# A change to a kernel

A Trainium2 kernel in raw Bass. Each change is traced through the code before it is run; then its result is given, and at the end why.

## The inputs

From the reference program:

~~~python
kernel_name = 'mk_prb_d1_jaxref_r8_c2b5ee'
~~~

The reference program's inputs, by name, type and shape:

~~~text
L0_attn_x: float32 [16, 256, 128]
L0_attn_Wq: float32 [128, 128]
L0_attn_bq: float32 [128]
L0_attn_Wk: float32 [128, 128]
L0_attn_bk: float32 [128]
L0_attn_Wv: float32 [128, 128]
L0_attn_bv: float32 [128]
L0_attn_Wq2: float32 [128, 128]
L0_attn_bq2: float32 [128]
L0_attn_Wk2: float32 [128, 128]
L0_attn_bk2: float32 [128]
L0_attn_Wv2: float32 [128, 128]
L0_attn_bv2: float32 [128]
L0_attn_Wo: float32 [128, 128]
L0_attn_bo: float32 [128]
L0_attn_gamma: float32 [128]
L0_attn_beta: float32 [128]
L0_ffn_wg: float32 [64, 128]
L0_ffn_shared_w1: float32 [768, 128]
L0_ffn_shared_w2: float32 [128, 384]
L0_ffn_expert_w1: float32 [64, 768, 128]
L0_ffn_expert_w2: float32 [64, 128, 384]
~~~

## The kernel

This version passes the check below. Parts that the changes do not touch are left out, as marked.

~~~python
import concourse.bass as bass
from concourse import mybir
from contextlib import ExitStack
def since(count):
    return max(count, 0) if isinstance(count, int) else count
def moments(eng, s, t, mean, var, step, k, eps, done):
    ALU = mybir.AluOpType
    t0, t1, t2 = t[:, 0, :], t[:, 1, :], t[:, 2, :]
    eng.tensor_tensor(t0, s[:, :, 1], s[:, :, 4], ALU.add).then_inc(step, 1)
    eng.tensor_tensor(t1, s[:, :, 1], s[:, :, 4], ALU.subtract).then_inc(step, 1)
    eng.tensor_tensor(t2, s[:, :, 2], s[:, :, 5], ALU.add).then_inc(step, 1)
    eng.wait_ge(step, k + 3)
    eng.tensor_scalar(mean, t0, 0.5, None, ALU.mult).then_inc(step, 1)
    eng.scalar_tensor_tensor(t1, t1, 0.25, t1, ALU.mult, ALU.mult).then_inc(step, 1)
    eng.wait_ge(step, k + 5)
    eng.scalar_tensor_tensor(t2, t2, 1.0 / 128, t1, ALU.mult, ALU.add).then_inc(step, 1)
    eng.wait_ge(step, k + 6)
    eng.tensor_scalar(var, t2, eps, None, ALU.add).then_inc(done, 1)
def block_kernel(nc, x, wqT, wkT, wvT, wq2, wk2, wv2, wo, bq, bk, bv, bq2, bk2, bv2, bo, gamma, beta,
                 wgT, shared_w, expert_w, ident_d, upper_d, before_d, slot_d, cols_d, block4_d, jrow_d,
                 earlier_d, head_d, out):
    fp32, fp16, bf16, i32 = mybir.dt.float32, mybir.dt.float16, mybir.dt.bfloat16, mybir.dt.int32
    ALU, ACT, AX = mybir.AluOpType, mybir.ActivationFunctionType, mybir.AxisListType
    P = 128
    B, L, D = x.shape
    T = B * L
    NT = T // P
    TB = L // P
    E = wgT.shape[1]
    M = 4
    NG = E // M
    CAP, TOPK = 160, 8
    REST = CAP - P
    FC = expert_w.shape[2] // P // 3
    ROW = D + E
    H, DH = 16, D // 16
    NGP = NG + 2
    EPS_LN, EPS_ATT, EPS_QK = 1e-5, 1e-3, 1e-6
    F32_EPS = 1.1920929e-07
    NC_X = 4
    TC = NT // NC_X
    assert NG == B and M * NT == P and P + REST == CAP
    ctx = ExitStack()
    with ctx:
        def sb(name, shape, dt=fp32):
            return ctx.enter_context(nc.sbuf_tensor(name, shape, dt))
        def sem(name):
            return ctx.enter_context(nc.semaphore(name))
        def dram(name, shape, dt=fp32):
            return nc.dram_tensor(name, shape, dt, kind="Internal").ap()
        xng = dram("xng", [T + P, ROW])
        cum_d = dram("cum_d", [E, NT, P], fp16)
        acc = dram("acc", [T + P, D])
        ident = sb("ident", [P, P])
        upper_f, upper = sb("upper_f", [P, P]), sb("upper", [P, P], bf16)
        before_f, before = sb("before_f", [P, P]), sb("before", [P, P], fp16)
        slot_f, slot = sb("slot_f", [P, CAP]), sb("slot", [P, CAP], fp16)
        cols = sb("cols", [P, 8])
        block4 = sb("block4", [P, M])
        jrow = sb("jrow", [P, M + 1])
        earlier, head = sb("earlier", [P, P]), sb("head", [P, P])
        ones, half = sb("ones", [P, P]), sb("half", [P, 8])
# ... lines 63 to 97 left out
        ohr = sb("ohr", [P, M, REST], fp16)
        thr, cnt, tok, hit = (sb(n, [P, M + 1]) for n in ("thr", "cnt", "tok", "hit"))
        le = sb("le", [P, M + 1, P], fp16)
        v_all = sb("v_all", [P, NGP, M + 1])
        idx_all = sb("idx_all", [P, NGP, M + 1], i32)
        idx_g, idx_s = sb("idx_g", [P, M + 1], i32), sb("idx_s", [P, M + 1], i32)
        gath = sb("gath", [P, M + 1, ROW])
        ew = [sb(f"ew{m}", [P, 9 * P]) for m in range(M)]
        xe = sb("xe", [P, M, CAP])
        si, ac = sb("si", [P, 2, FC, CAP]), sb("ac", [P, 2, FC, CAP])
        wr_t, wrest = sb("wr_t", [P, M]), sb("wrest", [P, 1])
        ys = sb("ys", [P, M + 2, D])
        vrep, eq, dup_t = sb("vrep", [P, P]), sb("eq", [P, P]), sb("dup_t", [P, P])
        dup, first, vr = sb("dup", [P, 1]), sb("first", [P, 1]), sb("vr", [P, 1])
        u1, eu, f = (sb(n, [P, TB, 2 * D]) for n in ("u1", "eu", "f"))
        vT = sb("vT", [P, L])
        S_s, qk = sb("S_s", [P, D]), sb("qk", [P, TB, D])
# ... lines 115 to 118 left out
        bank = [ctx.enter_context(nc.psum_tensor(f"bank{i}", [P, 512], fp32)) for i in range(8)]
# ... lines 120 to 134 left out
        gate_c, wt_c, gw_ready, wrest_c = sem("gate_c"), sem("wt_c"), sem("gw_ready"), sem("wrest_c")
        h2_ready = sem("h2_ready")
        waited, waited_sp = sem("waited"), sem("waited_sp")
        gw_out = [sem(f"gw_out{s}") for s in range(2)]
        cump_ready, cum_ready = sem("cump_ready"), sem("cum_ready")
        cum_out = [sem(f"cum_out{s}") for s in range(2)]
        cum_in, tab_zero, cntf_done = sem("cum_in"), sem("tab_zero"), sem("cntf_done")
        base_mm, base_done, jb_done = sem("base_mm"), sem("base_done"), sem("jb_done")
        oh_ready, tab_mm, tab_step, idx_ready = (sem(n) for n in ("oh_ready", "tab_mm", "tab_step", "idx_ready"))
        idxg_c, idxs_c = sem("idxg_copied"), sem("idxs_copied")
        g_in = [sem(f"gathered{m}") for m in range(M + 1)]
        w_in = [sem(f"expert_in{m}") for m in range(M)]
        s_shw = sem("shared_in")
        xeP, xe_done, wrest_done = sem("xe_psum"), sem("xe_done"), sem("wrest_done")
        h_ready, si_ready, ac_ready, y_ready, y_used = (sem(n) for n in
            ("h_ready", "silu_ready", "act_ready", "y_ready", "y_used"))
        ys_ready, s_sc = sem("ys_ready"), [sem(f"scattered{m}") for m in range(M + 1)]
        vrep_ready, vrepT_ready, eq_step, idxs_ready, sum_mm, ysum_ready = (sem(n) for n in
            ("vrep_ready", "vrepT_ready", "eq_step", "idxrest_ready", "sum_mm", "ysum_ready"))
# ... lines 154 to 167 left out
        Y, R, X, A = (bank[3], bank[4]), bank[5], bank[6], bank[7]
        UNITS = M
        NCONST, NATT_IN, NZERO = 9, 17, 7
        ORDER_G = (M, 0, 1, 2, 3)
        def hview(u, which, n):
            return bank[(2 * u + 1 - which) % 3][:, 0:FC * n].rearrange("p (c n) -> p c n", c=FC)
# ... lines 174 to 210 left out
            def store_residual(a):
                sp.wait_ge(res_step, 5 * a + 5)
                sp.sem_inc(waited_sp, 1)
                sp.dma_start(res_st[a, :, :, :], x_sb[:, bass.ds(TB * a, TB), :]).then_inc(res_out, 16)
# ... lines 215 to 228 left out
            def loads(g):
                for m in range(M):
                    sp.wait_ge(y_ready, UNITS * g + 1 + m)
                    sp.sem_inc(waited_sp, 1)
                    sp.dma_start(ew[m][:, :], expert_w[M * g + M + m, :, :]).then_inc(w_in[m], 16)
# ... lines 234 to 237 left out
        def _(pool):
# ... lines 239 to 258 left out
            def attention_rstd(a):
                pool.wait_ge(v2_ready, a + 1)
                pool.tensor_tensor(m2[:, 5, :], m2[:, 4, :], half[:, 0:TB], ALU.pow).then_inc(r2_ready, 1)
# ... lines 262 to 277 left out
                pool.wait_ge(gw_out[s], 16 * B // 2)
            pool.wait_ge(zero_out, 16 * NZERO)
            added_to = (out, acc)
            def gather(g, m):
                pool.wait_ge(idx_ready, g + 1)
                pool.wait_ge(g_in[m], 16 * g)
                pool.sem_inc(waited, 1)
                pool.tensor_copy(idx_g[:, m:m + 1], idx_all[:, g, m:m + 1]).then_inc(idxg_c, 1)
                pool.wait_ge(idxg_c, (M + 1) * g + ORDER_G.index(m) + 1)
                pool.sem_inc(waited, 1)
                pool.indirect_dma_start(out=gath[:, m, :], out_offset=None, in_=xng,
                                        in_offset=bass.IndirectOffsetOnAxis(ap=idx_g[:, m:m + 1], axis=0)
                                        ).then_inc(g_in[m], 16)
            def scatter(g, m):
                prev = {0: 4, 1: 3, 2: 0, 3: 1, 4: 2}[m]
                pool.wait_ge(s_sc[prev], 16 * (g + (1 if prev < m else 0)))
                pool.wait_ge(s_sc[m], 16 * g)
                if m < M:
                    pool.sem_inc(waited, 1)
                    pool.tensor_copy(idx_s[:, m:m + 1], idx_all[:, g, m:m + 1]).then_inc(idxs_c, 1)
                    pool.wait_ge(idxs_c, M * g + m + 1)
                    pool.wait_ge(ys_ready, (M + 1) * g + m + 1)
                    src = ys[:, m, :]
                else:
                    pool.wait_ge(idxs_ready, g + 1)
                    pool.wait_ge(ysum_ready, g + 1)
                    src = ys[:, M + 1, :]
                pool.sem_inc(waited, 1)
                pool.indirect_dma_start(out=added_to[m % 2], out_offset=bass.IndirectOffsetOnAxis(ap=idx_s[:, m:m + 1], axis=0),
                                        in_=src, in_offset=None, compute_op=ALU.add).then_inc(s_sc[m], 16)
            def group(g, last):
                if not last:
                    pool.wait_ge(wrest_done, g + 1)
                    pool.wait_ge(xeP, (M + 1) * g + 2)
                    gather(g + 1, M)
                for m in range(M):
                    scatter(g, m)
                    if not last:
                        gather(g + 1, m)
                scatter(g, M)
            for m in ORDER_G:
                gather(0, m)
            pool.wait_ge(res_out, 16 * B)
            group(0, False)
            with pool.Fori(1, NG - 1) as g:
                group(g, False)
            group(NG - 1, True)
            for m in range(M + 1):
                pool.wait_ge(s_sc[m], 16 * NG)
            pool.dma_start(out[0:T, :].rearrange("(p r) d -> p (r d)", p=P), acc[0:T, :].rearrange("(p r) d -> p (r d)", p=P),
                           max_dma_last_dim=4096, accum_op=ALU.add).then_inc(out_sem, 16)
            pool.wait_ge(out_sem, 16)
        @block.scalar
        def _(act):
# ... lines 332 to 336 left out
            act.dma_start(out[T:T + P, :], zeros[:, 0:D]).then_inc(zero_out, 16)
            act.dma_start(xng[T:T + P, :], zeros[:, 0:ROW]).then_inc(zero_out, 16)
            def shared_silu(a, k):
                act.wait_ge(sh_h2, 2 * a + k + 1)
                act.activation(si[:, k, :, 0:P], hview(k, 1, P), ACT.Silu).then_inc(sh_si, 1)
            def step(b, s, attend):
                a = None if not attend else b - 1 if b is not None else B - 1
# ... lines 344 to 362 left out
                if b is not None:
                    act.wait_ge(cump_ready, b + 1)
                    act.wait_ge(cum_out[s], 16 * ((b - s) // 2 if isinstance(b, int) else ring_i))
                    act.activation(cum[:, s, :, :], RT[0:E, 0:L].rearrange("e (j t) -> e j t", j=TB),
                                   ACT.Copy).then_inc(cum_ready, 1)
                if attend:
                    act.wait_ge(oTp_ready, a + 1)
                    act.wait_ge(z_ready, a)
                    act.activation(oT_s[:, :], A1[:, 0:L], ACT.Copy).then_inc(oT_done, 1)
            step(0, 0, False)
            step(1, 1, True)
# ... lines 374 to 377 left out
            def silu(g, u):
                act.wait_ge(h2_ready, UNITS * g + u + 1)
                act.activation(si[:, u % 2, :, :], hview(u, 1, CAP), ACT.Silu).then_inc(si_ready, 1)
            def xe_copy(g, k):
                act.wait_ge(xeP, (M + 1) * g + max(k, 1) + 1)
                if k == 0:
                    act.wait_ge(h_ready, UNITS * g)
                    act.activation(xe[:, :, P:CAP], X[:, 0:P].rearrange("p (m r) -> p m r", m=M),
                                   ACT.Copy).then_inc(xe_done, 1)
                else:
                    r = 1 if k == 1 else 0
                    act.activation(xe[:, k - 1, 0:P], X[:, r * P:(r + 1) * P], ACT.Copy).then_inc(xe_done, 1)
            def group(g):
                xe_copy(g, 0)
                xe_copy(g, 1)
                silu(g, 0)
                xe_copy(g, 2)
                silu(g, 1)
                xe_copy(g, 3)
                silu(g, 2)
                xe_copy(g, 4)
                silu(g, 3)
            group(0)
            with act.Fori(1, NG) as g:
                group(g)
        @block.vector
        def _(dve):
            dve.memset(ones[:, :], 1.0).then_inc(set_done, 1)
            dve.memset(zeros[:, :], 0.0).then_inc(zdone, 1)
            for c in range(NC_X):
# ... lines 408 to 428 left out
            def shared_act(a, k):
                dve.wait_ge(sh_si, 2 * a + k + 1)
                dve.wait_ge(sh_h, 2 * a + k + 1)
                dve.wait_ge(sh_y, 2 * a)
                dve.tensor_tensor(ac[:, k, :, 0:P], si[:, k, :, 0:P], hview(k, 0, P), ALU.mult).then_inc(sh_ac, 1)
            def finish_scale(a):
                dve.wait_ge(v2_ready, a + 1)
                for j in range(TB):
                    dve.scalar_tensor_tensor(yg[:, j, :], y[:, j, :], m2[:, 3, j:j + 1], gamma_b[:, :], ALU.subtract, ALU.mult).then_inc(res_step, 1)
            def finish_rstd(a):
                dve.wait_ge(res_step, 5 * a + 2)
                dve.wait_ge(r2_ready, a + 1)
                for j in range(TB):
                    dve.tensor_scalar(yg[:, j, :], yg[:, j, :], m2[:, 5, j:j + 1], None, ALU.mult).then_inc(res_step, 1)
            def finish_add(a):
                xg = x_sb[:, bass.ds(TB * a, TB), :]
                dve.wait_ge(res_step, 5 * a + 4)
                dve.wait_ge(y_used, a + 1)
                dve.tensor_tensor(xg, xg, yg[:, :, :], ALU.add).then_inc(res_step, 1)
# ... lines 448 to 548 left out
            dve.wait_ge(base_mm, 1)
            dve.tensor_copy(base[:, :], bank[5][:, 0:NGP]).then_inc(base_done, 1)
            dve.wait_ge(cntf_done, 1)
            dve.tensor_tensor(nxt[:, :], bank[5][:, 0:NGP], cnt_f[:, :], ALU.add).then_inc(base_done, 1)
            dve.wait_ge(base_done, 2)
            for m in range(M):
                dve.tensor_scalar(jb[:, :, m, 1], base[:, :], block4[:, m:m + 1], None, ALU.mult).then_inc(jb_done, 1)
            dve.tensor_copy(jb[:, :, M, 1], base[:, :]).then_inc(jb_done, 1)
            dve.tensor_copy(jb[:, :, :, 0], jrow[:, :].unsqueeze(1).to_broadcast([P, NGP, M + 1])).then_inc(jb_done, 1)
            def table_hot(q):
                dve.wait_ge(tab_mm, q)
                dve.tensor_scalar(ge[:, :], slot[:, :], base[:, bass.ds(q, 1)], None, ALU.is_ge).then_inc(oh_ready, 1)
                dve.wait_ge(oh_ready, 3 * q + 1)
                dve.scalar_tensor_tensor(oh[:, :], slot[:, :], nxt[:, bass.ds(q, 1)], ge[:, :], ALU.is_lt, ALU.mult).then_inc(oh_ready, 1)
                dve.wait_ge(oh_ready, 3 * q + 2)
                dve.tensor_tensor(ohr[:, :, :], oh[:, P:CAP].unsqueeze(1).to_broadcast([P, M, REST]),
                                  block4[:, :].unsqueeze(2).to_broadcast([P, M, REST]), ALU.mult).then_inc(oh_ready, 1)
            def table_tokens(q):
                N = 8
                small = X[:, P:P + 10].rearrange("p (k a) -> p k a", a=2)
                dve.wait_ge(tab_mm, q + 1)
                dve.wait_ge(idx_ready, q)
                dve.tensor_tensor(thr[:, :], cols[:, 0:M + 1], small[:, :, 1], ALU.subtract).then_inc(tab_step, 1)
                dve.wait_ge(tab_step, N * q + 1)
                dve.tensor_tensor(le[:, 0:M, :], A[:, :].rearrange("p (m t) -> p m t", m=M),
                                  thr[:, 0:M].unsqueeze(2).to_broadcast([P, M, P]), ALU.is_le).then_inc(tab_step, 1)
                dve.tensor_scalar(le[:, M, :], X[:, 0:P], thr[:, M:M + 1], None, ALU.is_le).then_inc(tab_step, 1)
                dve.tensor_scalar(hit[:, :], small[:, :, 0], 0.0, None, ALU.is_gt).then_inc(tab_step, 1)
                dve.wait_ge(tab_step, N * q + 4)
                dve.tensor_reduce(cnt[:, :], le[:, :, :], AX.X, ALU.add).then_inc(tab_step, 1)
                dve.wait_ge(tab_step, N * q + 5)
                dve.scalar_tensor_tensor(tok[:, :], small[:, :, 0], float(P), cnt[:, :], ALU.mult, ALU.add).then_inc(tab_step, 1)
                dve.wait_ge(tab_step, N * q + 6)
                dve.scalar_tensor_tensor(tok[:, :], tok[:, :], cols[:, 6:7], hit[:, :], ALU.subtract, ALU.mult).then_inc(tab_step, 1)
                dve.wait_ge(tab_step, N * q + 7)
                dve.tensor_scalar(v_all[:, q, :], tok[:, :], cols[:, 5:6], None, ALU.add).then_inc(tab_step, 1)
                dve.wait_ge(tab_step, N * q + 8)
                dve.tensor_copy(idx_all[:, q, :], v_all[:, q, :]).then_inc(idx_ready, 1)
            def act_mul(g, u):
                dve.wait_ge(si_ready, UNITS * g + u + 1)
                dve.wait_ge(h_ready, UNITS * g + u + 1)
                dve.wait_ge(y_ready, UNITS * g + max(u - 1, 0))
                dve.tensor_tensor(ac[:, u % 2, :, :], si[:, u % 2, :, :], hview(u, 0, CAP), ALU.mult).then_inc(ac_ready, 1)
            def y_copy(g, m):
                dve.wait_ge(y_ready, UNITS * g + 1 + m)
                dve.wait_ge(s_sc[m], 16 * g)
                r = m % 2
                dve.tensor_scalar(ys[:, m, :], Y[r][:, 0:P], gath[:, m, bass.ds(D + M * g + m, 1)],
                                  None, ALU.mult).then_inc(ys_ready, 1)
            def group(g):
                dve.wait_ge(idx_ready, g + 1)
                dve.tensor_scalar(vrep[:, :], ones[:, :], v_all[:, g, M:M + 1], None, ALU.mult).then_inc(vrep_ready, 1)
                dve.wait_ge(g_in[M], 16 * g + 16)
                dve.tensor_tensor(wr_t[:, :], gath[:, M, bass.ds(D + M * g, M)], block4[:, :], ALU.mult).then_inc(wrest_c, 1)
                dve.wait_ge(wrest_c, g + 1)
                dve.tensor_reduce(wrest[:, :], wr_t[:, :], AX.X, ALU.add).then_inc(wrest_done, 1)
                dve.wait_ge(vrepT_ready, g + 1)
                dve.wait_ge(sum_mm, g)
                dve.tensor_scalar(eq[:, :], R[:, 0:P], v_all[:, g, M:M + 1], None, ALU.is_equal).then_inc(eq_step, 1)
                table_hot(g + 2)
                act_mul(g, 0)
                dve.wait_ge(eq_step, 5 * g + 1)
                dve.tensor_tensor(dup_t[:, :], eq[:, :], earlier[:, :], ALU.mult).then_inc(eq_step, 1)
                dve.wait_ge(eq_step, 5 * g + 2)
                dve.tensor_reduce(dup[:, :], dup_t[:, :], AX.X, ALU.add).then_inc(eq_step, 1)
                dve.wait_ge(eq_step, 5 * g + 3)
                dve.tensor_scalar(first[:, :], dup[:, :], 0.5, None, ALU.is_lt).then_inc(eq_step, 1)
                act_mul(g, 1)
                y_copy(g, 0)
                dve.wait_ge(eq_step, 5 * g + 4)
                dve.scalar_tensor_tensor(vr[:, :], v_all[:, g, M:M + 1], cols[:, 5:6], first[:, :], ALU.subtract, ALU.mult).then_inc(eq_step, 1)
                act_mul(g, 2)
                y_copy(g, 1)
                dve.wait_ge(eq_step, 5 * g + 5)
                dve.wait_ge(s_sc[M], 16 * g)
                dve.tensor_scalar(idx_s[:, M:M + 1], vr[:, :], cols[:, 5:6], None, ALU.add).then_inc(idxs_ready, 1)
                act_mul(g, 3)
                y_copy(g, 2)
                table_tokens(g + 2)
                y_copy(g, 3)
                dve.wait_ge(wrest_done, g + 1)
                dve.tensor_scalar(ys[:, M, :], R[:, 0:P], wrest[:, 0:1], None, ALU.mult).then_inc(ys_ready, 1)
                dve.wait_ge(sum_mm, g + 1)
                dve.wait_ge(s_sc[M], 16 * g)
                dve.tensor_copy(ys[:, M + 1, :], R[:, 0:P]).then_inc(ysum_ready, 1)
            for q in range(2):
                table_hot(q)
                dve.wait_ge(jb_done, M + 2)
                table_tokens(q)
            group(0)
            with dve.Fori(1, NG) as g:
                group(g)
        @block.tensor
        def _(pe):
            pe.wait_ge(s_w, 16 * NATT_IN)
# ... lines 644 to 650 left out
            def shared_up(a, k, sa):
                for half_ in (1, 0):
                    pe.wait_ge(sh_ac, 2 * a)
                    pe.wait_ge(sh_si, 2 * a + (k if half_ == 0 else 0))
                    for c in range(FC):
                        w = shw[:, (half_ * FC + c) * P:(half_ * FC + c + 1) * P]
                        last = pe.matmul(hview(k, half_, P)[:, c, :], w, xT[:, sa, k * P:(k + 1) * P], start=True, stop=True)
                    last.then_inc(sh_h2 if half_ else sh_h, 1)
            def shared_down(a, k):
                pe.wait_ge(sh_ac, 2 * a + k + 1)
                pe.wait_ge(y_used, a)
                for c in range(FC):
                    last = pe.matmul(YS[:, k * P:(k + 1) * P], ac[:, k, c, 0:P], shw[:, (2 * FC + c) * P:(2 * FC + c + 1) * P],
                                     start=(c == 0), stop=(c == FC - 1))
                last.then_inc(sh_y, 1)
# ... lines 666 to 725 left out
            pe.wait_ge(cum_in, 16 * 2 * M)
            pe.matmul(bank[5][:, 0:NGP], before[:, :], cumL[:, :, P - 1], start=True, stop=True).then_inc(base_mm, 1)
            def table(q):
                pe.wait_ge(oh_ready, 3 * q + 3)
                pe.matmul(A[:, :], oh[:, 0:P], cumR[:, q, :, :].rearrange("p m t -> p (m t)"), start=True, stop=True)
                pe.matmul(X[:, P:P + 8], oh[:, 0:P], jb[:, q, 0:M, :].rearrange("p m a -> p (m a)"), start=True, stop=True)
                pe.matmul(X[:, 0:P], ohr[:, :, :].rearrange("p m r -> p (m r)"), cumL[:, q, :], start=True, stop=True)
                pe.matmul(X[:, P + 8:P + 10], ohr[:, :, :].rearrange("p m r -> p (m r)"), jb[:, q, M, :], start=True, stop=True).then_inc(tab_mm, 1)
            def up(g, u):
                pe.wait_ge(ac_ready, UNITS * g + max(u - 1, 0))
                pe.wait_ge(xe_done, (M + 1) * g + u + 2)
                pe.wait_ge(w_in[u], 16 * g + 16)
                for half_ in (1, 0):
                    if half_ == 0:
                        pe.wait_ge(si_ready, UNITS * g + u)
                    for c in range(FC):
                        k = half_ * FC + c
                        last = pe.matmul(hview(u, half_, CAP)[:, c, :], ew[u][:, k * P:(k + 1) * P], xe[:, u, :], start=True, stop=True)
                    last.then_inc(h2_ready if half_ else h_ready, 1)
            def down(g, m):
                r = m % 2
                pe.wait_ge(ac_ready, UNITS * g + m + 1)
                pe.wait_ge(ys_ready, (M + 1) * g + max(m - 1, 0))
                for c in range(FC):
                    pe.matmul(Y[r][:, 0:P], ac[:, r, c, 0:P], ew[m][:, (6 + c) * P:(7 + c) * P],
                              start=(c == 0), stop=(c == FC - 1))
                pe.wait_ge(eq_step, 5 * g + 1)
                for c in range(FC):
                    last = pe.matmul(R[32 * m:32 * m + 32, 0:P], ac[:, r, c, P:CAP], ew[m][:, (6 + c) * P:(7 + c) * P],
                                     start=(c == 0), stop=(c == FC - 1))
                last.then_inc(y_ready, 1)
            def rows_T(g, k):
                if k == 1:
                    pe.wait_ge(g_in[M], 16 * g + 16)
                    pe.wait_ge(g_in[0], 16 * g + 16)
                    pe.transpose(X[:, 0:P], gath[:, M, 0:D], ident[:, :])
                    pe.transpose(X[:, P:2 * P], gath[:, 0, 0:D], ident[:, :]).then_inc(xeP, 2)
                else:
                    pe.wait_ge(g_in[k - 1], 16 * g + 16)
                    pe.wait_ge(xe_done, (M + 1) * g + k)
                    pe.transpose(X[:, 0:P], gath[:, k - 1, 0:D], ident[:, :]).then_inc(xeP, 1)
            def group(g):
                pe.wait_ge(idx_ready, g + 2)
                rows_T(g, 1)
                pe.wait_ge(vrep_ready, g + 1)
                pe.wait_ge(ysum_ready, g)
                pe.transpose(R[:, 0:P], vrep[:, :], ident[:, :]).then_inc(vrepT_ready, 1)
                up(g, 0)
                rows_T(g, 2)
                up(g, 1)
                down(g, 0)
                rows_T(g, 3)
                up(g, 2)
                down(g, 1)
                rows_T(g, 4)
                up(g, 3)
                down(g, 2)
                pe.wait_ge(xe_done, (M + 1) * (g + 1))
                table(g + 2)
                down(g, 3)
                pe.wait_ge(ys_ready, (M + 1) * g + M + 1)
                pe.matmul(R[:, 0:P], eq[:, :], ys[:, M, :], start=True, stop=True).then_inc(sum_mm, 1)
            pe.wait_ge(jb_done, M + 2)
            table(0)
            pe.wait_ge(idx_ready, 1)
            table(1)
            group(0)
            with pe.Fori(1, NG) as g:
                group(g)
_VECTORS = ['bq', 'bk', 'bv', 'bq2', 'bk2', 'bv2', 'bo', 'gamma', 'beta']
def kernel(**inputs):
    import numpy as _np
    import concourse.bacc as _bacc
    from concourse import mybir as _mybir
    from concourse.bass_utils import run_bass_kernel_spmd as _run
    a = {n: _np.asarray(v) for n, v in inputs.items()}
    P, M = 128, 4
    x = a['L0_attn_x']
    B, L, D = x.shape
    NT = B * L // P
    def packed(w1, w2):
        up = _np.swapaxes(w1, -1, -2)
        down = _np.swapaxes(w2, -1, -2)
        c = down.shape[-2] // P
        down = down.reshape(down.shape[:-2] + (c, P, D))
        down = _np.swapaxes(down, -3, -2).reshape(down.shape[:-3] + (P, c * D))
        return _np.concatenate([up, down], axis=-1)
    arrays = {'x': x}
    for n in ('Wq', 'Wk', 'Wv'):
        arrays[n + 'T'] = a['L0_attn_' + n].T
    for n in ('Wq2', 'Wk2', 'Wv2', 'Wo'):
        arrays[n] = a['L0_attn_' + n]
    for n in _VECTORS:
        arrays[n] = a['L0_attn_' + n]
    arrays['wgT'] = a['L0_ffn_wg'].T
    arrays['shared_w'] = packed(a['L0_ffn_shared_w1'], a['L0_ffn_shared_w2'])
    arrays['expert_w'] = packed(a['L0_ffn_expert_w1'], a['L0_ffn_expert_w2'])
    p = _np.arange(P)
    row, col = p[:, None], p[None, :]
    rest = P + p % 32
    cols = _np.stack([p, p, p, p, rest, B * L + p, B * L + p + P, -_np.ones(P)], axis=1)
    block4 = (row // 32 == _np.arange(M)[None, :])
    jrow = _np.concatenate([block4 * (row % 32 + 1), row % 32 + 1], axis=1)
    constants = {
        'ident': row == col,
        'upper': row <= col,
        'before': (row // 32 == col // 32) & (row < col),
        'slots': _np.broadcast_to(_np.arange(160)[None, :], (P, 160)),
        'cols': cols,
        'block4': block4,
        'jrow': jrow,
        'earlier': col < row,
        'head': row // 8 == col // 8,
    }
    for n, v in constants.items():
        arrays['c_' + n] = v.astype(_np.float32)
    nc = _bacc.Bacc("TRN2", target_bir_lowering=False, num_devices=1)
    given, args = {}, []
    for n, v in arrays.items():
        v = _np.ascontiguousarray(v)
        given[f"in_{n}"] = v
        args.append(nc.dram_tensor(f"in_{n}", v.shape, _mybir.dt.from_np(v.dtype), kind="ExternalInput").ap())
    args.append(nc.dram_tensor("out_0", (B * L + P, D), _mybir.dt.float32, kind="ExternalOutput").ap())
    block_kernel(nc, *args)
    r = _run(nc, [given], core_ids=[0])
    return r.results[0]["out_0"][:B * L].reshape(B, L, D)
~~~

## The check

Each version is built for the chip and then run in the instruction-level simulator with its race detector on. The run must end, and the outputs must be finite and agree with the reference within bounds. A version can fail by a data race, a semaphore race, a deadlock, NaN or inf, wrong values, a read of memory that it has not written, or a refusal by the build. The simulator fills memory that was never written with NaN and refuses most reads of bytes that still belong to an earlier tile.

## Change 1, to the kernel above

~~~diff
--- before.py
+++ after.py
@@ -34,7 +34,7 @@
     FC = expert_w.shape[2] // P // 3
     ROW = D + E
     H, DH = 16, D // 16
-    NGP = NG + 2
+    NGP = NG + 1
     EPS_LN, EPS_ATT, EPS_QK = 1e-5, 1e-3, 1e-6
     F32_EPS = 1.1920929e-07
     NC_X = 4
@@ -98,17 +98,17 @@
         ohr = sb("ohr", [P, M, REST], fp16)
         thr, cnt, tok, hit = (sb(n, [P, M + 1]) for n in ("thr", "cnt", "tok", "hit"))
         le = sb("le", [P, M + 1, P], fp16)
+        nar = sb("nar", [P, P + 2 * (M + 1)])
         v_all = sb("v_all", [P, NGP, M + 1])
-        idx_all = sb("idx_all", [P, NGP, M + 1], i32)
-        idx_g, idx_s = sb("idx_g", [P, M + 1], i32), sb("idx_s", [P, M + 1], i32)
-        gath = sb("gath", [P, M + 1, ROW])
+        idx_g, idx_s = sb("idx_g", [P, 2, M + 1], i32), sb("idx_s", [P, 2, M + 1], i32)
+        gath = sb("gath", [P, 2, M + 1, ROW])
         ew = [sb(f"ew{m}", [P, 9 * P]) for m in range(M)]
-        xe = sb("xe", [P, M, CAP])
+        xe = sb("xe", [P, 2, M, CAP])
         si, ac = sb("si", [P, 2, FC, CAP]), sb("ac", [P, 2, FC, CAP])
-        wr_t, wrest = sb("wr_t", [P, M]), sb("wrest", [P, 1])
+        wr_t, wrest = sb("wr_t", [P, M]), sb("wrest", [P, 2])
         ys = sb("ys", [P, M + 2, D])
-        vrep, eq, dup_t = sb("vrep", [P, P]), sb("eq", [P, P]), sb("dup_t", [P, P])
-        dup, first, vr = sb("dup", [P, 1]), sb("first", [P, 1]), sb("vr", [P, 1])
+        vrep, eq, dup_t = sb("vrep", [P, P]), sb("eq", [P, 2, P]), sb("dup_t", [P, P])
+        dup, first_, vr = sb("dup", [P, 1]), sb("first", [P, 1]), sb("vr", [P, 1])
         u1, eu, f = (sb(n, [P, TB, 2 * D]) for n in ("u1", "eu", "f"))
         vT = sb("vT", [P, L])
         S_s, qk = sb("S_s", [P, D]), sb("qk", [P, TB, D])
@@ -141,7 +141,7 @@
         cum_in, tab_zero, cntf_done = sem("cum_in"), sem("tab_zero"), sem("cntf_done")
         base_mm, base_done, jb_done = sem("base_mm"), sem("base_done"), sem("jb_done")
         oh_ready, tab_mm, tab_step, idx_ready = (sem(n) for n in ("oh_ready", "tab_mm", "tab_step", "idx_ready"))
-        idxg_c, idxs_c = sem("idxg_copied"), sem("idxs_copied")
+        idxs_c, nar_done, rest_done = sem("idxs_copied"), sem("narrow_copied"), sem("rest_scaled")
         g_in = [sem(f"gathered{m}") for m in range(M + 1)]
         w_in = [sem(f"expert_in{m}") for m in range(M)]
         s_shw = sem("shared_in")
@@ -278,50 +278,59 @@
                 pool.wait_ge(gw_out[s], 16 * B // 2)
             pool.wait_ge(zero_out, 16 * NZERO)
             added_to = (out, acc)
-            def gather(g, m):
-                pool.wait_ge(idx_ready, g + 1)
-                pool.wait_ge(g_in[m], 16 * g)
-                pool.sem_inc(waited, 1)
-                pool.tensor_copy(idx_g[:, m:m + 1], idx_all[:, g, m:m + 1]).then_inc(idxg_c, 1)
-                pool.wait_ge(idxg_c, (M + 1) * g + ORDER_G.index(m) + 1)
-                pool.sem_inc(waited, 1)
-                pool.indirect_dma_start(out=gath[:, m, :], out_offset=None, in_=xng,
-                                        in_offset=bass.IndirectOffsetOnAxis(ap=idx_g[:, m:m + 1], axis=0)
+            def gather(g, p, m):
+                pool.indirect_dma_start(out=gath[:, p, m, :], out_offset=None, in_=xng,
+                                        in_offset=bass.IndirectOffsetOnAxis(ap=idx_g[:, p, m:m + 1], axis=0)
                                         ).then_inc(g_in[m], 16)
-            def scatter(g, m):
-                prev = {0: 4, 1: 3, 2: 0, 3: 1, 4: 2}[m]
-                pool.wait_ge(s_sc[prev], 16 * (g + (1 if prev < m else 0)))
-                pool.wait_ge(s_sc[m], 16 * g)
+            def scatter(g, p, m):
+                prev = {0: 3, 1: M, 2: 0, 3: 1, M: 2}[m]
+                pool.wait_ge(s_sc[prev], 16 * (g + (1 if m >= 2 else 0)))
                 if m < M:
-                    pool.sem_inc(waited, 1)
-                    pool.tensor_copy(idx_s[:, m:m + 1], idx_all[:, g, m:m + 1]).then_inc(idxs_c, 1)
-                    pool.wait_ge(idxs_c, M * g + m + 1)
-                    pool.wait_ge(ys_ready, (M + 1) * g + m + 1)
+                    pool.wait_ge(idxs_c, g + 1)
+                    pool.wait_ge(ys_ready, M * g + m + 1)
                     src = ys[:, m, :]
                 else:
                     pool.wait_ge(idxs_ready, g + 1)
                     pool.wait_ge(ysum_ready, g + 1)
                     src = ys[:, M + 1, :]
                 pool.sem_inc(waited, 1)
-                pool.indirect_dma_start(out=added_to[m % 2], out_offset=bass.IndirectOffsetOnAxis(ap=idx_s[:, m:m + 1], axis=0),
+                pool.indirect_dma_start(out=added_to[(p + m) % 2],
+                                        out_offset=bass.IndirectOffsetOnAxis(ap=idx_s[:, p, m:m + 1], axis=0),
                                         in_=src, in_offset=None, compute_op=ALU.add).then_inc(s_sc[m], 16)
-            def group(g, last):
-                if not last:
-                    pool.wait_ge(wrest_done, g + 1)
-                    pool.wait_ge(xeP, (M + 1) * g + 2)
-                    gather(g + 1, M)
-                for m in range(M):
-                    scatter(g, m)
-                    if not last:
-                        gather(g + 1, m)
-                scatter(g, M)
+            def group(g, p, first, last):
+                if not first:
+                    scatter(g - 1, 1 - p, 2)
+                if not last:
+                    pool.wait_ge(idx_ready, g + 2)
+                    if not first:
+                        pool.wait_ge(wrest_done, g)
+                        pool.wait_ge(xeP, (M + 1) * g)
+                    pool.sem_inc(waited, 1)
+                    gather(g + 1, 1 - p, M)
+                    gather(g + 1, 1 - p, 0)
+                if not first:
+                    scatter(g - 1, 1 - p, 3)
+                if not last:
+                    gather(g + 1, 1 - p, 1)
+                if not first:
+                    scatter(g - 1, 1 - p, M)
+                if not last:
+                    gather(g + 1, 1 - p, 2)
+                scatter(g, p, 0)
+                if not last:
+                    gather(g + 1, 1 - p, 3)
+                scatter(g, p, 1)
+            pool.wait_ge(idx_ready, 1)
             for m in ORDER_G:
-                gather(0, m)
+                gather(0, 0, m)
             pool.wait_ge(res_out, 16 * B)
-            group(0, False)
-            with pool.Fori(1, NG - 1) as g:
-                group(g, False)
-            group(NG - 1, True)
+            group(0, 0, True, False)
+            with pool.Fori(0, NG // 2 - 1) as i:
+                group(2 * i + 1, 1, False, False)
+                group(2 * i + 2, 0, False, False)
+            group(NG - 1, 1, False, True)
+            for m in (2, 3, M):
+                scatter(NG - 1, 1, m)
             for m in range(M + 1):
                 pool.wait_ge(s_sc[m], 16 * NG)
             pool.dma_start(out[0:T, :].rearrange("(p r) d -> p (r d)", p=P), acc[0:T, :].rearrange("(p r) d -> p (r d)", p=P),
@@ -378,28 +387,67 @@
             def silu(g, u):
                 act.wait_ge(h2_ready, UNITS * g + u + 1)
                 act.activation(si[:, u % 2, :, :], hview(u, 1, CAP), ACT.Silu).then_inc(si_ready, 1)
-            def xe_copy(g, k):
-                act.wait_ge(xeP, (M + 1) * g + max(k, 1) + 1)
+            def xe_copy(g, p, k):
                 if k == 0:
-                    act.wait_ge(h_ready, UNITS * g)
-                    act.activation(xe[:, :, P:CAP], X[:, 0:P].rearrange("p (m r) -> p m r", m=M),
+                    act.wait_ge(xeP, (M + 1) * g + 2)
+                    act.activation(xe[:, p, :, P:CAP], X[:, 0:P].rearrange("p (m r) -> p m r", m=M),
                                    ACT.Copy).then_inc(xe_done, 1)
                 else:
+                    act.wait_ge(xeP, (M + 1) * g + k + 1)
                     r = 1 if k == 1 else 0
-                    act.activation(xe[:, k - 1, 0:P], X[:, r * P:(r + 1) * P], ACT.Copy).then_inc(xe_done, 1)
-            def group(g):
-                xe_copy(g, 0)
-                xe_copy(g, 1)
+                    act.activation(xe[:, p, k - 1, 0:P], X[:, r * P:(r + 1) * P], ACT.Copy).then_inc(xe_done, 1)
+            def y_copy(g, p, m):
+                act.wait_ge(y_ready, UNITS * g + 1 + m)
+                act.wait_ge(s_sc[m], 16 * g)
+                act.activation(ys[:, m, :], Y[m % 2][:, 0:P], ACT.Copy,
+                               scale=gath[:, p, m, bass.ds(D + M * g + m, 1)]).then_inc(ys_ready, 1)
+            def narrow_copy(q):
+                act.wait_ge(tab_mm, q + 1)
+                act.wait_ge(idx_ready, q)
+                act.activation(nar[:, :], X[:, 0:P + 2 * (M + 1)], ACT.Copy).then_inc(nar_done, 1)
+            def rest_copy(g, p):
+                act.wait_ge(wrest_done, g + 1)
+                act.wait_ge(y_ready, UNITS * (g + 1))
+                act.activation(ys[:, M, :], R[:, 0:P], ACT.Copy, scale=wrest[:, p:p + 1]).then_inc(rest_done, 1)
+            def sum_copy(g):
+                act.wait_ge(sum_mm, g + 1)
+                act.wait_ge(s_sc[M], 16 * g)
+                act.activation(ys[:, M + 1, :], A[:, 0:P], ACT.Copy).then_inc(ysum_ready, 1)
+            def group(g, p, first, last):
+                if not first:
+                    y_copy(g - 1, 1 - p, 2)
                 silu(g, 0)
-                xe_copy(g, 2)
+                xe_copy(g, p, 2)
+                if not first:
+                    y_copy(g - 1, 1 - p, 3)
+                    rest_copy(g - 1, 1 - p)
                 silu(g, 1)
-                xe_copy(g, 3)
+                xe_copy(g, p, 3)
+                if not first:
+                    sum_copy(g - 1)
+                y_copy(g, p, 0)
                 silu(g, 2)
-                xe_copy(g, 4)
+                xe_copy(g, p, 4)
+                y_copy(g, p, 1)
+                if not last:
+                    narrow_copy(g + 2)
                 silu(g, 3)
-            group(0)
-            with act.Fori(1, NG) as g:
-                group(g)
+                if not last:
+                    xe_copy(g + 1, 1 - p, 0)
+                    xe_copy(g + 1, 1 - p, 1)
+            narrow_copy(0)
+            narrow_copy(1)
+            xe_copy(0, 0, 0)
+            xe_copy(0, 0, 1)
+            group(0, 0, True, False)
+            with act.Fori(0, NG // 2 - 1) as i:
+                group(2 * i + 1, 1, False, False)
+                group(2 * i + 2, 0, False, False)
+            group(NG - 1, 1, False, True)
+            y_copy(NG - 1, 1, 2)
+            y_copy(NG - 1, 1, 3)
+            rest_copy(NG - 1, 1)
+            sum_copy(NG - 1)
         @block.vector
         def _(dve):
             dve.memset(ones[:, :], 1.0).then_inc(set_done, 1)
@@ -563,17 +611,17 @@
                 dve.wait_ge(oh_ready, 3 * q + 2)
                 dve.tensor_tensor(ohr[:, :, :], oh[:, P:CAP].unsqueeze(1).to_broadcast([P, M, REST]),
                                   block4[:, :].unsqueeze(2).to_broadcast([P, M, REST]), ALU.mult).then_inc(oh_ready, 1)
-            def table_tokens(q):
-                N = 8
-                small = X[:, P:P + 10].rearrange("p (k a) -> p k a", a=2)
-                dve.wait_ge(tab_mm, q + 1)
-                dve.wait_ge(idx_ready, q)
+            small = nar[:, P:P + 2 * (M + 1)].rearrange("p (k a) -> p k a", a=2)
+            N = 8
+            def table_compare(q):
+                dve.wait_ge(nar_done, q + 1)
                 dve.tensor_tensor(thr[:, :], cols[:, 0:M + 1], small[:, :, 1], ALU.subtract).then_inc(tab_step, 1)
                 dve.wait_ge(tab_step, N * q + 1)
                 dve.tensor_tensor(le[:, 0:M, :], A[:, :].rearrange("p (m t) -> p m t", m=M),
                                   thr[:, 0:M].unsqueeze(2).to_broadcast([P, M, P]), ALU.is_le).then_inc(tab_step, 1)
-                dve.tensor_scalar(le[:, M, :], X[:, 0:P], thr[:, M:M + 1], None, ALU.is_le).then_inc(tab_step, 1)
+                dve.tensor_scalar(le[:, M, :], nar[:, 0:P], thr[:, M:M + 1], None, ALU.is_le).then_inc(tab_step, 1)
                 dve.tensor_scalar(hit[:, :], small[:, :, 0], 0.0, None, ALU.is_gt).then_inc(tab_step, 1)
+            def table_tokens(q, p):
                 dve.wait_ge(tab_step, N * q + 4)
                 dve.tensor_reduce(cnt[:, :], le[:, :, :], AX.X, ALU.add).then_inc(tab_step, 1)
                 dve.wait_ge(tab_step, N * q + 5)
@@ -582,62 +630,61 @@
                 dve.scalar_tensor_tensor(tok[:, :], tok[:, :], cols[:, 6:7], hit[:, :], ALU.subtract, ALU.mult).then_inc(tab_step, 1)
                 dve.wait_ge(tab_step, N * q + 7)
                 dve.tensor_scalar(v_all[:, q, :], tok[:, :], cols[:, 5:6], None, ALU.add).then_inc(tab_step, 1)
-                dve.wait_ge(tab_step, N * q + 8)
-                dve.tensor_copy(idx_all[:, q, :], v_all[:, q, :]).then_inc(idx_ready, 1)
+                dve.tensor_scalar(idx_g[:, p, :], tok[:, :], cols[:, 5:6], None, ALU.add).then_inc(idx_ready, 1)
             def act_mul(g, u):
                 dve.wait_ge(si_ready, UNITS * g + u + 1)
                 dve.wait_ge(h_ready, UNITS * g + u + 1)
-                dve.wait_ge(y_ready, UNITS * g + max(u - 1, 0))
+                dve.wait_ge(y_ready, since(UNITS * g + u - 1))
                 dve.tensor_tensor(ac[:, u % 2, :, :], si[:, u % 2, :, :], hview(u, 0, CAP), ALU.mult).then_inc(ac_ready, 1)
-            def y_copy(g, m):
-                dve.wait_ge(y_ready, UNITS * g + 1 + m)
-                dve.wait_ge(s_sc[m], 16 * g)
-                r = m % 2
-                dve.tensor_scalar(ys[:, m, :], Y[r][:, 0:P], gath[:, m, bass.ds(D + M * g + m, 1)],
-                                  None, ALU.mult).then_inc(ys_ready, 1)
-            def group(g):
+            def group(g, p, first, last):
+                vM = v_all[:, g, M:M + 1]
                 dve.wait_ge(idx_ready, g + 1)
-                dve.tensor_scalar(vrep[:, :], ones[:, :], v_all[:, g, M:M + 1], None, ALU.mult).then_inc(vrep_ready, 1)
-                dve.wait_ge(g_in[M], 16 * g + 16)
-                dve.tensor_tensor(wr_t[:, :], gath[:, M, bass.ds(D + M * g, M)], block4[:, :], ALU.mult).then_inc(wrest_c, 1)
+                if not first:
+                    act_mul(g - 1, 3)
+                if not last:
+                    table_tokens(g + 1, 1 - p)
+                dve.wait_ge(vrepT_ready, g)
+                dve.tensor_scalar(vrep[:, :], ones[:, :], vM, None, ALU.mult).then_inc(vrep_ready, 1)
+                dve.wait_ge(vrepT_ready, g + 1)
+                dve.wait_ge(sum_mm, since(g - 1))
+                dve.tensor_scalar(eq[:, p, :], A[:, 0:P], vM, None, ALU.is_equal).then_inc(eq_step, 1)
+                act_mul(g, 0)
+                if not first:
+                    dve.wait_ge(s_sc[3], 16 * (g - 1))
+                    dve.wait_ge(s_sc[M], 16 * (g - 1))
+                dve.tensor_copy(idx_s[:, p, 0:M], idx_g[:, p, 0:M]).then_inc(idxs_c, 1)
+                dve.tensor_tensor(wr_t[:, :], gath[:, p, M, bass.ds(D + M * g, M)], block4[:, :], ALU.mult).then_inc(wrest_c, 1)
                 dve.wait_ge(wrest_c, g + 1)
-                dve.tensor_reduce(wrest[:, :], wr_t[:, :], AX.X, ALU.add).then_inc(wrest_done, 1)
-                dve.wait_ge(vrepT_ready, g + 1)
-                dve.wait_ge(sum_mm, g)
-                dve.tensor_scalar(eq[:, :], R[:, 0:P], v_all[:, g, M:M + 1], None, ALU.is_equal).then_inc(eq_step, 1)
-                table_hot(g + 2)
-                act_mul(g, 0)
+                dve.wait_ge(rest_done, since(g - 1))
+                dve.tensor_reduce(wrest[:, p:p + 1], wr_t[:, :], AX.X, ALU.add).then_inc(wrest_done, 1)
+                if not last:
+                    table_hot(g + 2)
+                act_mul(g, 1)
                 dve.wait_ge(eq_step, 5 * g + 1)
-                dve.tensor_tensor(dup_t[:, :], eq[:, :], earlier[:, :], ALU.mult).then_inc(eq_step, 1)
+                dve.tensor_tensor(dup_t[:, :], eq[:, p, :], earlier[:, :], ALU.mult).then_inc(eq_step, 1)
                 dve.wait_ge(eq_step, 5 * g + 2)
                 dve.tensor_reduce(dup[:, :], dup_t[:, :], AX.X, ALU.add).then_inc(eq_step, 1)
                 dve.wait_ge(eq_step, 5 * g + 3)
-                dve.tensor_scalar(first[:, :], dup[:, :], 0.5, None, ALU.is_lt).then_inc(eq_step, 1)
-                act_mul(g, 1)
-                y_copy(g, 0)
+                dve.tensor_scalar(first_[:, :], dup[:, :], 0.5, None, ALU.is_lt).then_inc(eq_step, 1)
                 dve.wait_ge(eq_step, 5 * g + 4)
-                dve.scalar_tensor_tensor(vr[:, :], v_all[:, g, M:M + 1], cols[:, 5:6], first[:, :], ALU.subtract, ALU.mult).then_inc(eq_step, 1)
+                dve.scalar_tensor_tensor(vr[:, :], vM, cols[:, 5:6], first_[:, :], ALU.subtract, ALU.mult).then_inc(eq_step, 1)
+                dve.wait_ge(eq_step, 5 * g + 5)
+                dve.tensor_scalar(idx_s[:, p, M:M + 1], vr[:, :], cols[:, 5:6], None, ALU.add).then_inc(idxs_ready, 1)
                 act_mul(g, 2)
-                y_copy(g, 1)
-                dve.wait_ge(eq_step, 5 * g + 5)
-                dve.wait_ge(s_sc[M], 16 * g)
-                dve.tensor_scalar(idx_s[:, M:M + 1], vr[:, :], cols[:, 5:6], None, ALU.add).then_inc(idxs_ready, 1)
-                act_mul(g, 3)
-                y_copy(g, 2)
-                table_tokens(g + 2)
-                y_copy(g, 3)
-                dve.wait_ge(wrest_done, g + 1)
-                dve.tensor_scalar(ys[:, M, :], R[:, 0:P], wrest[:, 0:1], None, ALU.mult).then_inc(ys_ready, 1)
-                dve.wait_ge(sum_mm, g + 1)
-                dve.wait_ge(s_sc[M], 16 * g)
-                dve.tensor_copy(ys[:, M + 1, :], R[:, 0:P]).then_inc(ysum_ready, 1)
-            for q in range(2):
-                table_hot(q)
-                dve.wait_ge(jb_done, M + 2)
-                table_tokens(q)
-            group(0)
-            with dve.Fori(1, NG) as g:
-                group(g)
+                if not last:
+                    table_compare(g + 2)
+            table_hot(0)
+            dve.wait_ge(jb_done, M + 2)
+            table_compare(0)
+            table_tokens(0, 0)
+            table_hot(1)
+            table_compare(1)
+            group(0, 0, True, False)
+            with dve.Fori(0, NG // 2 - 1) as i:
+                group(2 * i + 1, 1, False, False)
+                group(2 * i + 2, 0, False, False)
+            group(NG - 1, 1, False, True)
+            act_mul(NG - 1, 3)
         @block.tensor
         def _(pe):
             pe.wait_ge(s_w, 16 * NATT_IN)
@@ -731,67 +778,84 @@
                 pe.matmul(X[:, P:P + 8], oh[:, 0:P], jb[:, q, 0:M, :].rearrange("p m a -> p (m a)"), start=True, stop=True)
                 pe.matmul(X[:, 0:P], ohr[:, :, :].rearrange("p m r -> p (m r)"), cumL[:, q, :], start=True, stop=True)
                 pe.matmul(X[:, P + 8:P + 10], ohr[:, :, :].rearrange("p m r -> p (m r)"), jb[:, q, M, :], start=True, stop=True).then_inc(tab_mm, 1)
-            def up(g, u):
-                pe.wait_ge(ac_ready, UNITS * g + max(u - 1, 0))
+            def up(g, p, u):
                 pe.wait_ge(xe_done, (M + 1) * g + u + 2)
                 pe.wait_ge(w_in[u], 16 * g + 16)
                 for half_ in (1, 0):
-                    if half_ == 0:
+                    if u > 0 and half_ == 1:
+                        pe.wait_ge(ac_ready, since(UNITS * g + u - 1))
+                    else:
                         pe.wait_ge(si_ready, UNITS * g + u)
+                        if u == 0 and half_ == 0:
+                            pe.wait_ge(ac_ready, UNITS * g)
                     for c in range(FC):
                         k = half_ * FC + c
-                        last = pe.matmul(hview(u, half_, CAP)[:, c, :], ew[u][:, k * P:(k + 1) * P], xe[:, u, :], start=True, stop=True)
+                        last = pe.matmul(hview(u, half_, CAP)[:, c, :], ew[u][:, k * P:(k + 1) * P], xe[:, p, u, :], start=True, stop=True)
                     last.then_inc(h2_ready if half_ else h_ready, 1)
             def down(g, m):
                 r = m % 2
                 pe.wait_ge(ac_ready, UNITS * g + m + 1)
-                pe.wait_ge(ys_ready, (M + 1) * g + max(m - 1, 0))
+                pe.wait_ge(ys_ready, since(M * g + m - 1))
                 for c in range(FC):
                     pe.matmul(Y[r][:, 0:P], ac[:, r, c, 0:P], ew[m][:, (6 + c) * P:(7 + c) * P],
                               start=(c == 0), stop=(c == FC - 1))
-                pe.wait_ge(eq_step, 5 * g + 1)
+                if m == 0:
+                    pe.wait_ge(rest_done, g)
                 for c in range(FC):
                     last = pe.matmul(R[32 * m:32 * m + 32, 0:P], ac[:, r, c, P:CAP], ew[m][:, (6 + c) * P:(7 + c) * P],
                                      start=(c == 0), stop=(c == FC - 1))
                 last.then_inc(y_ready, 1)
-            def rows_T(g, k):
+            def rows_T(g, p, k):
                 if k == 1:
+                    pe.wait_ge(nar_done, g + 2)
                     pe.wait_ge(g_in[M], 16 * g + 16)
+                    pe.transpose(X[:, 0:P], gath[:, p, M, 0:D], ident[:, :])
                     pe.wait_ge(g_in[0], 16 * g + 16)
-                    pe.transpose(X[:, 0:P], gath[:, M, 0:D], ident[:, :])
-                    pe.transpose(X[:, P:2 * P], gath[:, 0, 0:D], ident[:, :]).then_inc(xeP, 2)
+                    pe.transpose(X[:, P:2 * P], gath[:, p, 0, 0:D], ident[:, :]).then_inc(xeP, 2)
                 else:
                     pe.wait_ge(g_in[k - 1], 16 * g + 16)
                     pe.wait_ge(xe_done, (M + 1) * g + k)
-                    pe.transpose(X[:, 0:P], gath[:, k - 1, 0:D], ident[:, :]).then_inc(xeP, 1)
-            def group(g):
-                pe.wait_ge(idx_ready, g + 2)
-                rows_T(g, 1)
+                    pe.transpose(X[:, 0:P], gath[:, p, k - 1, 0:D], ident[:, :]).then_inc(xeP, 1)
+            def rest_sum(g, p):
+                pe.wait_ge(rest_done, g + 1)
+                pe.matmul(A[:, 0:P], eq[:, p, :], ys[:, M, :], start=True, stop=True).then_inc(sum_mm, 1)
+            def group(g, p, first, last):
+                up(g, p, 0)
+                rows_T(g, p, 2)
+                if not first:
+                    down(g - 1, 3)
                 pe.wait_ge(vrep_ready, g + 1)
-                pe.wait_ge(ysum_ready, g)
-                pe.transpose(R[:, 0:P], vrep[:, :], ident[:, :]).then_inc(vrepT_ready, 1)
-                up(g, 0)
-                rows_T(g, 2)
-                up(g, 1)
+                pe.wait_ge(tab_step, 8 * (g + 1) + 2)
+                pe.transpose(A[:, 0:P], vrep[:, :], ident[:, :]).then_inc(vrepT_ready, 1)
+                up(g, p, 1)
+                rows_T(g, p, 3)
+                pe.wait_ge(eq_step, 5 * g + 1)
+                if not first:
+                    rest_sum(g - 1, 1 - p)
                 down(g, 0)
-                rows_T(g, 3)
-                up(g, 2)
+                up(g, p, 2)
+                rows_T(g, p, 4)
                 down(g, 1)
-                rows_T(g, 4)
-                up(g, 3)
+                if not last:
+                    pe.wait_ge(ysum_ready, g)
+                    pe.wait_ge(xe_done, (M + 1) * (g + 1))
+                    table(g + 2)
+                up(g, p, 3)
+                if not last:
+                    rows_T(g + 1, 1 - p, 1)
                 down(g, 2)
-                pe.wait_ge(xe_done, (M + 1) * (g + 1))
-                table(g + 2)
-                down(g, 3)
-                pe.wait_ge(ys_ready, (M + 1) * g + M + 1)
-                pe.matmul(R[:, 0:P], eq[:, :], ys[:, M, :], start=True, stop=True).then_inc(sum_mm, 1)
             pe.wait_ge(jb_done, M + 2)
             table(0)
             pe.wait_ge(idx_ready, 1)
             table(1)
-            group(0)
-            with pe.Fori(1, NG) as g:
-                group(g)
+            rows_T(0, 0, 1)
+            group(0, 0, True, False)
+            with pe.Fori(0, NG // 2 - 1) as i:
+                group(2 * i + 1, 1, False, False)
+                group(2 * i + 2, 0, False, False)
+            group(NG - 1, 1, False, True)
+            down(NG - 1, 3)
+            rest_sum(NG - 1, 1)
 _VECTORS = ['bq', 'bk', 'bv', 'bq2', 'bk2', 'bv2', 'bo', 'gamma', 'beta']
 def kernel(**inputs):
     import numpy as _np
~~~

### Trace

1. Hunks in order.
- `NGP` goes from NG+2 to NG+1.
- `nar` is added and `idx_all` goes; `idx_g`, `idx_s`, `gath`, `xe`, `eq` and `wrest` get a parity slot p.
- Semaphores: `idxg_c` goes; `nar_done` and `rest_done` come.
- Pool: gathers lose their waits and copies; scatters 2, 3, M slip one group; `added_to[(p + m) % 2]`.
- ACT: takes `y_copy`, `narrow_copy`, `rest_copy` and `sum_copy`; xe copies 0 and 1 move a group early.
- DVE: `table_tokens` is split; `act_mul(g-1, 3)` slips a group.
- PE: vrep transpose and rest sum move from R (bank 5) to A (bank 7); down 3 slips; `rows_T(g+1, 1)` comes early.

2. Is NG+1 enough tables? `table_hot`, `table` and `table_compare` run q = 0, 1, then g+2 for g = 0..NG-2, so the largest q is NG. `table_tokens` stops at NG-1. Trips: `Fori(0, NG // 2 - 1)` covers groups 1..NG-2, with 0 and NG-1 outside. The lines that fill `cumL`/`cumR` are left out; the printed indices fit.

3. `tab_step`: compare adds 4 and tokens adds 4. compare(0) 4, tokens(0) 8, compare(1) 12, tokens(1) 16, compare(2) 20. `N * q + 4` fits each. The read of `v_all[g]` follows a later `tab_step` wait (compare(g+1) ends past 8g+8). Closed.

4. Bank 7 (A). The transpose in group g waits `tab_step >= 8(g+1)+2`, the A compare of table g+1. `eq_step >= 5g+1` precedes `rest_sum(g-1)`. `table(g+2)` waits `ysum_ready >= g`, i.e. `sum_copy(g-1)`. The last group has no table: does the final `rest_sum(NG-1)` overwrite A under `sum_copy(NG-2)`? It waits `rest_done >= NG`, and `rest_copy(NG-1)` follows that copy on ACT, whose queue the Trainium skill (PSUM) calls strict FIFO. Closed.

5. Bank 6 (X). rows_T 2, 3, 4 wait `xe_done` 5g+2, 5g+3, 5g+4; the table waits 5g+5; `rows_T(g+1, 1)` waits `nar_done >= g+3`, which is `narrow_copy(g+2)`. `nar` itself is rewritten after `idx_ready >= q`, past tokens(q-1). Only ACT reads X now. Closed.

6. Banks 0–2. u=0 uses 0,1; u=1 uses 2,0; u=2 uses 1,2; u=3 uses 0,1. `up(g,0)` waits `si_ready 4g` for bank 0 and `ac_ready 4g` for bank 1. `up(g,1)` waits `ac_ready 4g`, past `act_mul(g-1,2)` on bank 2, then `si_ready 4g+1`. u=2 waits ac 4g+1, si 4g+2; u=3 waits ac 4g+2, si 4g+3. `si[0]` for `silu(g,0)` is free because `down(g-1,2)` waited `ac_ready 4g-1` earlier on PE. `ac` is guarded by `y_ready 4g+u-1`.

7. Banks 3–5. `ys_ready` is now four per group; `down(g,m)` waits 4g+m-1, the copy of m-2. R is rewritten at m=0 after `rest_done >= g`. `rest_copy(g)` waits y_ready 4(g+1). `ys[:, M]` is rewritten only after downs that follow `rest_sum(g-1)` on PE. Closed.

8. Scatter chains. Even group: out, acc, out, acc, out; odd group: acc, out, acc, out, acc. Predecessors 3→next 0, M→next 1, 0→2, 1→3, 2→M share a destination and each is waited. Each `s_sc[m]` is also waited on Pool before its next increment. `idx_s` slot p is rewritten after `s_sc[3]` and `s_sc[M]` reach 16(g-1), which imply 0, 1, 2. Closed.

9. Gather buffers. `gath[1-p]` slots M and 0 follow `wrest_done g`, `xeP 5g` and the earlier ys waits; slots 1, 2, 3 follow scatters that waited for the ACT scale reads. `idx_g[1-p]` is rewritten after `act_mul(g-1,3)`, whose `h_ready 4g` implies all rows of g-1 were transposed. The removed DVE wait on `g_in[M]` is covered: `act_mul(g,0)` needs up(g,0), hence xe copy 0, hence rows_T. Closed for data.

10. Gather semaphores. Removed: `pool.wait_ge(g_in[m], 16 * g)`. Is gather(g,m) known complete when gather(g+1,m) is issued on the same `g_in[m]`? In group 0, Pool issues `gather(0, 0, m)` five times, waits `res_out`, then with first=True only `idx_ready >= 2`, and issues gather(1,1,M), (1,1,0), (1,1,1), (1,1,2). `idx_ready` 2 comes from tokens(1), which depends on table(1), narrow_copy(1) and compare(1); none of these waits on `g_in`. So two 16-increments may be in flight on `g_in[M]`, `g_in[0]`, `g_in[1]`, `g_in[2]` at once.

11. Who waits there? PE `rows_T(0,0,1)`: `pe.wait_ge(g_in[M], 16 * g + 16)`, i.e. 16. With gather(0,M) and gather(1,M) both outstanding, 16 can be a mix. The Trainium skill (DMA engines) names this: two DMAs in flight sharing one semaphore can let the wait pass before the earlier has fully landed. Does the common Pool queue order them? That page says one engine or queue is not a substitute for a completion wait, though its strongly ordered semaphore writes per SDMA engine soften the hazard. No printed wait closes it.

12. Middle trips. Before gather(g+1,M) and (g+1,0), scatter(g-1,2) waits ys_ready 4g-1; y_copy(g-1,2) follows xe_copy(g,1) on ACT, so `g_in[M]` and `g_in[0]` for g are done. Slot 1 follows y_copy(g-1,3), past xe_copy(g,2). Slot 2 follows `ysum_ready g`, past xe_copy(g,3). Slot 3 follows scatter(g,0), i.e. y_copy(g,0), which comes before `xe_copy(g, p, 4)`; so y_copy(g,0) does not prove gather(g,3) complete, and `rows_T(g,p,4)` waits on `g_in[3]`.

13. Deadlock. Group g on PE: up0, rows 2, down(g-1,3), transpose, up1, rows 3, rest_sum, down0, up2, rows 4, down1, table, up3, rows_T(g+1,1), down2. ACT supplies silu0 before up1's half 0, rest_copy before rest_sum, sum_copy and xe copy 4 before table, narrow before rows_T(g+1,1). DVE `table_hot(g+2)` precedes act_mul(g,1). Pool's gathers for g+1 need only scatters whose inputs already exist. No cycle appears.

14. Weighing. Buffers, banks and counts hold. The standing fault is `g_in[m]`: group 0's waits for 16 can be met by increments of gathers for groups 0 and 1, from the first group on. The forecast is a semaphore race, with some doubt over whether same-queue DMA increments are taken as ordered.

Verdict before the run: it fails with a semaphore race (chance of passing: 30 in 100).

### Result

The version failed with a semaphore race.

~~~text
SemaphoreRace: Pool (I-440) increments semaphore 165:gathered4 from 16 to 32 and is not ordered after PE (I-2420)'s wait for it >= 16, which can be met by Pool (I-422) (incremented it to 16) and also by this update: on hardware the wait may pass after either.
~~~

## Trying a fix

Steps 10 and 11 found this. `gathered4` is `g_in[M]`; I-422 is `gather(0, 0, M)`, I-440 is `gather(1, 1, M)`, and I-2420 waits for 16 in `rows_T(0, 0, 1)`. Waiting inside `gather` for the previous increment covers every slot, slot 3 included.

~~~diff
--- before.py
+++ after.py
@@ -280,4 +280,6 @@
             added_to = (out, acc)
             def gather(g, p, m):
+                pool.wait_ge(g_in[m], 16 * g)
+                pool.sem_inc(waited, 1)
                 pool.indirect_dma_start(out=gath[:, p, m, :], out_offset=None, in_=xng,
                                         in_offset=bass.IndirectOffsetOnAxis(ap=idx_g[:, p, m:m + 1], axis=0)
~~~

Each gather for group g now follows the full count 16g of its own semaphore, so its increment is ordered after every increment that the wait for 16 counted. The awaited gather is already issued and needs nothing later from Pool, so no deadlock appears. Parity slots, early gathers and slipped scatters remain. The main risk is a second fault hidden behind this early one, in the semaphores or banks of the later groups. Chance of passing: 77 in 100.

The patched version passed the check.

The run confirms that the wait in `gather` removes the race and that no second fault shows in this check; it was not a chip run. The patch cures the fault. It gives up overlap in group 0, where Pool holds each group 1 gather until that slot's first gather has landed. In later groups the wait repeats an order already held. The added `sem_inc` was not tested alone.

## Why change 1 failed

What protected these lines before was `pool.wait_ge(g_in[m], 16 * g)` in `gather`, with `pool.wait_ge(xeP, (M + 1) * g + 2)` as a second guard for slot M. Slots 0 to 3 had a second guard too: `gather(g + 1, m)` followed `scatter(g, m)`, whose wait on `ys_ready` comes after PE's wait on `g_in[m]`.

The rule: an increment that a wait did not count is safe when it is ordered after the wait, or after the increments that the wait counted. The Trainium skill on DMA engines gives the ground: two DMAs in flight on one semaphore can fill the count before the first has landed. The 16 SDMA engines finish independently, so a chip could transpose stale rows too; no chip run is given.

The trace in hindsight. Steps 10 and 11 decided it.

Step 12 speaks of the middle trips. The slot 3 gap is in group 0 only: from group 1 on, `scatter(g-1, 3)` waits for `s_sc[1]` at 16g, which counts `scatter(g-1, 1)`, issued on Pool after `gather(g, 3)`; the last group issues no gather. The message reports only slot M; the slot 3 gap is read from the code. The patched version closes it with `g_in[3]` at 16(g+1) before `gather(g+1, 3)`.

Step 13 is false in "need only scatters whose inputs already exist": `gather(g+1, M)` also waits `idx_ready` g+2 and, past group 0, `wrest_done` g and `xeP` 5g; `scatter(g, p, 0)` before slot 3 waits for `y_copy(g, 0)`.

The result settles step 14's doubt: same-queue increments are not taken as ordered. Step 2 left the `cumL`/`cumR` fill open.

To carry over. When prefetching gathers into a second buffer slot keeps one semaphore per stream, check that each new DMA on it is issued only after the previous count has been reached in full or the consumer's wait for it has passed, especially in the first group where guards are skipped.
